# A change to a kernel

A Trainium2 kernel in Tile for eight cores. Each change is traced through the code before it is run; then its result is given, and at the end why.

## The inputs

From the reference program:

~~~python
kernel_name = 'mk_seq_preln_d1_jaxref_r4_a5176c'
~~~

The reference program's inputs, by name, type and shape, before any split over the cores:

~~~text
L0_attn_x: bfloat16 [8, 512, 256]
L0_attn_qw: bfloat16 [256, 256]
L0_attn_qb: bfloat16 [256]
L0_attn_kw: bfloat16 [256, 256]
L0_attn_vw: bfloat16 [256, 256]
L0_attn_vb: bfloat16 [256]
L0_attn_ow: bfloat16 [256, 256]
L0_attn_ob: bfloat16 [256]
L0_attn_lna_w: bfloat16 [256]
L0_attn_lnb_w: bfloat16 [256]
L0_attn_lnc_w: bfloat16 [16]
L0_attn_lnd_w: bfloat16 [16]
L0_attn_lqw: bfloat16 [16, 16]
L0_attn_lqb: bfloat16 [16]
L0_attn_lkw: bfloat16 [16, 16]
L0_attn_lkb: bfloat16 [16]
L0_attn_lvw: bfloat16 [16, 16]
L0_attn_lvb: bfloat16 [16]
L0_ffn_router_weight: bfloat16 [32, 256]
L0_ffn_router_bias: bfloat16 [32]
L0_ffn_gate_w: bfloat16 [32, 128, 256]
L0_ffn_up_w: bfloat16 [32, 128, 256]
L0_ffn_down_w: bfloat16 [32, 256, 128]
L0_ffn_shared_gate_w: bfloat16 [256, 256]
L0_ffn_shared_up_w: bfloat16 [256, 256]
L0_ffn_shared_down_w: bfloat16 [256, 256]
~~~

## The kernel

This version passes the check below. Parts that the changes do not touch are left out, as marked.

~~~python
from concourse import mybir
import concourse.bass as bass
BF = mybir.dt.bfloat16
F32 = mybir.dt.float32
ALU = mybir.AluOpType
ACTF = mybir.ActivationFunctionType
AX = mybir.AxisListType
EPS = 1e-5
def input_shard_spec():
    c8 = ("core_a", "core_b", "hbm")
    return {n: (c8, None, None) for n in ("L0_attn_x", "L0_ffn_gate_w", "L0_ffn_up_w", "L0_ffn_down_w")}
def kernel(tc, ins, outs):
    nc = tc.nc
    V, S, G, T, SP = nc.vector, nc.scalar, nc.gpsimd, nc.tensor, nc.sync
    I = {k.replace("L0_", ""): v for k, v in ins.items()}
    out = outs[0]
    x = I["attn_x"][0]
    groups = [list(range(8))]
    from contextlib import ExitStack
    with ExitStack() as es:
        cp = es.enter_context(tc.tile_pool(name="const", bufs=1))
        wk = es.enter_context(tc.tile_pool(name="work", bufs=1))
        fp = es.enter_context(tc.tile_pool(name="ffn", bufs=5))
        ps = es.enter_context(tc.tile_pool(name="psum", bufs=3, space=bass.MemoryType.PSUM))
        ps3 = es.enter_context(tc.tile_pool(name="psum3", bufs=2, space=bass.MemoryType.PSUM))
        ps1 = es.enter_context(tc.tile_pool(name="psum1", bufs=1, space=bass.MemoryType.PSUM))
        cnt = [0]
        def ct(shape, dt=F32, pool=cp):
            cnt[0] += 1
            return pool.tile(shape, dt, name=f"t{cnt[0]}", tag=f"t{cnt[0]}")
        def psg():
            return ps3.tile([128, 512], F32, name="psg", tag="g")
        def psw():
            return ps1.tile([128, 512], F32, name="psw", tag="w")
        turn = [0]
        def psgb():
            turn[0] += 1
            if turn[0] % 3 == 0:
                return ps1.tile([128, 1024], BF, name="pswb", tag="w")
            return ps3.tile([128, 1024], BF, name="psgb", tag="g")
        def psm():
            return ps.tile([128, 512], F32, name="psm", tag="m")
        def psmb():
            return ps.tile([128, 1024], BF, name="psmb", tag="m")
        I32 = mybir.dt.int32
        ET = mybir.EngineType
        obr = ct([128, 256], BF)
        SP.dma_start(out=obr[:], in_=I["attn_ob"][:].partition_broadcast(128))
        xs = ct([128, 4, 256], BF)
        SP.dma_start(out=xs[:], in_=x.rearrange("(j p) h -> p j h", p=128))
        gn, un, dn = ct([128, 4, 256], BF), ct([128, 4, 256], BF), ct([128, 4, 256], BF)
        SP.dma_start(out=gn[:], in_=I["ffn_gate_w"].rearrange("e i h -> i e h"))
        SP.dma_start(out=un[:], in_=I["ffn_up_w"].rearrange("e i h -> i e h"))
        SP.dma_start(out=dn[:].rearrange("p e (a i) -> p e a i", a=2), in_=I["ffn_down_w"].rearrange("e (p a) i -> p e a i", a=2))
        xa = ct([16, 256], BF)
        S.dma_start(out=xa[:], in_=x[0:16, :])
        rwn = ct([32, 256], BF)
        S.dma_start(out=rwn[:], in_=I["ffn_router_weight"][:, :])
        rbr = ct([128, 32], BF)
        S.dma_start(out=rbr[:], in_=I["ffn_router_bias"][:].partition_broadcast(128))
        nat = {}
        def lnat(n, eng):
            t = ct([128, 2, 256], BF)
            eng.dma_start(out=t[:], in_=I[n].rearrange("(k p) c -> p k c", p=128))
            nat[n] = t
        for n in ("attn_qw", "attn_kw", "attn_vw", "attn_ow", "ffn_shared_gate_w", "ffn_shared_up_w", "ffn_shared_down_w"):
            lnat(n, SP)
        ident = ct([128, 128], BF)
        G.memset(ident[:], 0.0)
        G.affine_select(out=ident[:], in_=ident[:], compare_op=ALU.not_equal, fill=1.0, base=0,
                        pattern=[[-1, 128]], channel_multiplier=1)
        l3 = ct([16, 53], BF)
        for i, n in enumerate(("lqw", "lkw", "lvw")):
            G.dma_start(out=l3[:, i * 16:(i + 1) * 16], in_=I["attn_" + n][:, :])
        for i, n in enumerate(("lqb", "lkb", "lvb", "lnc_w", "lnd_w")):
            G.dma_start(out=l3[:, 48 + i:49 + i], in_=I["attn_" + n][:].unsqueeze(1))
        vr = ct([4, 256], BF)
        for i, n in enumerate(("attn_lna_w", "attn_lnb_w", "attn_qb", "attn_vb")):
            G.dma_start(out=vr[i:i + 1, :], in_=I[n][:].unsqueeze(0))
        mask4 = ct([64, 4], BF)
        G.memset(mask4[:], 1.0)
        G.affine_select(out=mask4[:], in_=mask4[:], compare_op=ALU.is_ge, fill=0.0, base=0,
                        pattern=[[-16, 4]], channel_multiplier=1)
        G.affine_select(out=mask4[:], in_=mask4[:], compare_op=ALU.is_ge, fill=0.0, base=15,
                        pattern=[[16, 4]], channel_multiplier=-1)
        bones = ct([64, 4], BF)
        V.tensor_scalar(bones[:], mask4[:], 1.0 / 16, None, op0=ALU.mult)
        ones = ct([128, 128], BF)
        V.memset(ones[:], 1.0)
        mhalf = ct([128, 4], F32)
        V.memset(mhalf[:], -0.5)
        cmat = ct([64, 4, 16], BF)
        V.scalar_tensor_tensor(
            cmat[:], mask4[:].unsqueeze(2).to_broadcast([64, 4, 16]), -1.0 / 16,
            ident[0:64, 0:64].rearrange("p (h d) -> p h d", h=4), op0=ALU.mult, op1=ALU.add)
        rep = ct([16, 4, 16], BF)
        V.tensor_copy(rep[:], ident[0:16, 0:16].unsqueeze(1).to_broadcast([16, 4, 16]))
        dsel = ct([64, 16], F32)
        V.tensor_reduce(dsel[:], ident[0:64, 0:64].rearrange("p (h d) -> p d h", h=4), axis=AX.X, op=ALU.max)
        id2 = ct([16, 2, 16], BF)
        V.tensor_copy(id2[:], ident[0:16, 0:16].unsqueeze(1).to_broadcast([16, 2, 16]))
        ones16 = ct([16, 128], F32)
        V.memset(ones16[:], 1.0)
# ... lines 104 to 112 left out
        V.memset(kTb[:], 0.0)
        msk4 = mask4[:].unsqueeze(2).to_broadcast([64, 4, 16])
        cm = cmat[:].rearrange("p h d -> p (h d)")
        id64 = ident[0:64, 0:64]
        def rsq(dst, src):
            n = src.shape[-1]
            G.tensor_tensor(dst, src, mhalf[0:src.shape[0], 0:n], op=ALU.pow)
        iof = ct([32, 32], F32)
        G.iota(iof[:], pattern=[[1, 32]], base=0, channel_multiplier=0, allow_small_or_imprecise_dtypes=True)
        ones_f = ct([32, 1], F32)
        V.memset(ones_f[:], 1.0)
        same = ct([32, 8, 2, 2], BF)
        G.affine_select(out=same[:].rearrange("p c g b -> p (c g b)"), in_=ones[0:32, 0:32], compare_op=ALU.is_gt, fill=0.0, base=0,
                        pattern=[[1, 32]], channel_multiplier=-1)
        gsel = ct([32, 2], BF)
        idr = ident[0:32, 0:32].rearrange("p (c g b) -> p g c b", c=8, g=2)
        with nc.allow_low_precision(reason="0/1 sums"):
            for g_ in range(2):
                V.tensor_reduce(gsel[:, g_:g_ + 1], idr[:, g_], axis=AX.XY, op=ALU.max)
        g16 = ct([32, 1], F32)
        V.tensor_scalar(g16[:], gsel[:, 1:2], 16.0, None, op0=ALU.mult)
        for g_ in range(2):
            V.tensor_scalar(same[:, :, g_, :], same[:, :, g_, :], gsel[:, g_:g_ + 1], None, op0=ALU.mult)
        cidx = ct([32, 1], BF)
        ioe = ct([32, 16], F32)
        G.iota(ioe[:], pattern=[[1, 16]], base=0, channel_multiplier=0, allow_small_or_imprecise_dtypes=True)
        ide = ct([32, 8, 2], F32)
        V.tensor_tensor(ide[:], idr[:, 0], idr[:, 1], op=ALU.add)
# ... lines 141 to 144 left out
        dall = ct([16, 8], F32)
        every = [ct([128, 8, 256], BF) for _ in range(4)]
        cc = es.enter_context(tc.collective(replica_groups=groups, shared_outs=[w_[:] for w_ in wall] + [dall[:]] + [e_[:] for e_ in every], sems=7))
        def gather(i, dst, src, pat="R p f -> S p R f"):
            inc = cc.remote_dma_broadcast_einops(dst[:], src[:], remote_sem=cc.sems[i], repeat=pat)
            cc.wait_inc(cc.sems[i], inc, acquire=[dst[:]])
        def own_stream():
            for q in range(2):
                mine = ct([128, 2, 768], BF)
                for b in range(2):
                    p_ = psgb()
                    for m, src in enumerate((gn, un, dn)):
                        for k in range(2):
                            T.transpose(p_[:, m * 256 + k * 128:m * 256 + (k + 1) * 128], src[:, 2 * q + b, k * 128:(k + 1) * 128], ident[:])
                    S.copy(mine[:, b, 0:512], p_[:, 0:512])
                    (S.copy if (q, b) != (0, 1) else V.tensor_copy)(mine[:, b, 512:768].rearrange("p (q a) -> p a q", a=2), p_[:, 512:768].rearrange("p (a q) -> p a q", a=2))
                    yield 0.75
                gather(q, wall[q], mine[:].rearrange("p b f -> p (b f)"))
        def route(lg, P, J, res):
# ... lines 164 to 210 left out
            if J == 1:
                V.scalar_tensor_tensor(s[:], tr[:, :, 0:32], 1e29, s[:], op0=ALU.is_ge, op1=ALU.mult, accum_out=ws[:])
            else:
                V.scalar_tensor_tensor(s[:], tr[:, :, 0:32], 1e29, s[:], op0=ALU.is_ge, op1=ALU.mult)
                yield 0.3
                V.tensor_reduce(ws[:], s[:], axis=AX.X, op=ALU.add)
            yield 0.3
            V.tensor_scalar(ws[:], ws[:], 1e-20, None, op0=ALU.add)
            yield 0.2
            V.reciprocal(ws[:], ws[:])
# ... lines 221 to 225 left out
        def listing(pT, lo, hi, wT_, width, res, lim=0):
            actm = ct([32, 1], F32)
            V.tensor_reduce(actm[:], pT[0:32, lo:hi], axis=AX.X, op=ALU.max)
            S.copy(wT_[:], pT[0:32, 0:width])
            yield 0.25 + 0.001 * width
            act, actf = ct([32, 1], BF), ct([32, 1], F32)
            V.tensor_scalar(act[:], actm[:], 0.0, None, op0=ALU.is_gt)
            V.tensor_scalar(actf[:], actm[:], 0.0, None, op0=ALU.is_gt)
            yield 0.3
            lp_ = psm()
            T.matmul(lp_[0:32, 0:1], lhsT=same[:].rearrange("p c g b -> p (c g b)"), rhs=act[:], start=True, stop=True)
            yield 0.25
            rkc = ct([32, 1], F32)
            V.tensor_tensor(rkc[:], lp_[0:32, 0:1], g16[:], op=ALU.add)
            yield 0.2
            OH = ct([32, 32], BF)
            V.tensor_scalar(OH[:], iof[:], rkc[:, 0:1], actf[:, 0:1], op0=ALU.is_equal, op1=ALU.mult)
            yield 0.35
            lq_ = psm()
            T.matmul(lq_[0:1, 0:32], lhsT=cidx[:], rhs=OH[:], start=True, stop=True)
            T.matmul(lq_[0:1, 32:34], lhsT=act[:], rhs=gsel[:], start=True, stop=True)
            wsp = psm()
            T.matmul(wsp[0:32, 0:width], lhsT=OH[:], rhs=wT_[:], start=True, stop=True)
            yield 0.4
            V.tensor_scalar(res["row"][:, 0:32], lq_[0:1, 0:32], 768.0, None, op0=ALU.mult)
            V.tensor_scalar(res["row"][:, 32:34], lq_[0:1, 32:34], float(lim), None, op0=ALU.max)
            nmx = ct([1, 1], F32)
            V.tensor_reduce(nmx[:], lq_[0:1, 32:34], axis=AX.X, op=ALU.max)
            V.tensor_copy(res["row"][:, 34:35], nmx[:])
            res["nmx"] = nmx
            res.update(wsp=wsp, OH=OH, actf=actf)
        rwT = ct([128, 2, 32], BF)
        xT = ct([128, 2, 512], BF)
        xn = ct([128, 4, 256], BF)
        xnT = [ct([128, 2, 256], BF) for _ in range(2)]
        obc = ct([128, 2], BF)
        cols = ct([128, 2, 4], BF)
        cols4 = ct([64, 4, 4], BF)
        lna, lnb = cols[:, :, 0], cols[:, :, 1]
        qb4, vb4 = cols4[:, :, 2], cols4[:, :, 3]
        row = ct([1, 40], I32)
        rowA = ct([1, 40], I32)
        wdr = nc.dram_tensor("wdr_slots", [32, 512], BF, kind="Internal")
        wb = [ct([128, 8, 256], BF) for _ in range(4)]
        wsl = ct([32, 512], BF)
        acc = [ps1.tile([128, 2, 256], F32, name=f"acc{b}", tag=f"acc{b}") for b in range(2)]
        obr2 = ct([1, 2, 256], BF)
        rb5 = ct([128, 32], F32)
        nat_t = {n: ct([128, 2, 256], BF) for n in nat}
        hA = ct([128, 2, 16], BF)
        ofs = ct([64, 4, 16], BF)
        wbA = ct([128, 512], BF)
        of2 = ct([64, 4, 2, 16], BF)
# ... lines 279 to 283 left out
        U = 10
# ... lines 285 to 289 left out
        def tr_nat(n, q):
            p_ = psgb()
            for ko in range(2):
                for k in range(2):
                    T.transpose(p_[:, k * 256 + ko * 128:k * 256 + (ko + 1) * 128], nat[n][:, ko, k * 128:(k + 1) * 128], ident[:])
            q(nat_t[n][:].rearrange("p k o -> p (k o)"), p_[:, 0:512])
        def main_a():
            for b in (1, 0):
                av = acc[b][:].rearrange("p j h -> p (j h)")
                T.matmul(av, lhsT=ident[:], rhs=xs[:, 2 * b:2 * b + 2, :].rearrange("p j h -> p (j h)"), start=True, stop=False, skip_group_check=True)
                T.matmul(av, lhsT=ones[0:1, :], rhs=obr[0:1, :].unsqueeze(1).to_broadcast([1, 2, 256]), start=False, stop=False, skip_group_check=True)
            for k in range(2):
                xp = psgb()
                for j in range(4):
                    T.transpose(xp[:, j * 128:(j + 1) * 128], xs[:, j, k * 128:(k + 1) * 128], ident[:])
                S.copy(xT[:, k, :], xp[:, 0:512])
            rwp = psmb()
            for k in range(2):
                T.transpose(rwp[:, k * 32:(k + 1) * 32], rwn[:, k * 128:(k + 1) * 128], ident[0:32, 0:32])
            for k in range(2):
                T.transpose(rwp[:, 128 + k * 128:256 + k * 128], obr[:, k * 128:(k + 1) * 128], ident[:])
            sts = [ct([128, 6]) for _ in range(4)]
            for j in (2, 3, 0, 1):
                V.bn_stats(sts[j][:], acc[j // 2][:, j % 2, :])
            for j in (2, 3, 0, 1):
                V.bn_aggr(mv4[:, j, :], sts[j][:])
# ... lines 316 to 318 left out
            v4 = ct([128, 4])
            V.tensor_scalar(v4[:], mv4[:, :, 1], EPS, None, op0=ALU.add)
            rsq(r4[:], v4[:])
            V.tensor_scalar(rb5[:], rbr[:], 0.5, None, op0=ALU.add)
            yield 0.6
            lgp = psm()
            keep["lgp"] = lgp
            for j in range(4):
                for k in range(2):
                    T.matmul(lgp[:, j * 32:(j + 1) * 32], lhsT=xT[:, k, j * 128:(j + 1) * 128], rhs=rwT[:, k, :], start=(k == 0), stop=False)
                for k in range(2):
                    T.matmul(lgp[:, j * 32:(j + 1) * 32], lhsT=obc[:, k:k + 1].to_broadcast([128, 128]), rhs=rwT[:, k, :], start=False, stop=(k == 1))
            for k in range(2):
                T.matmul(lgp[:, 128:160], lhsT=ones[:], rhs=rwT[:, k, :], start=(k == 0), stop=(k == 1))
            yield 0.8
        def main_b():
# ... lines 335 to 346 left out
            def norm_stream():
                for b in (1, 0):
                    for j in (2 * b, 2 * b + 1):
                        S.activation(xn[:, j, :], acc[b][:, j % 2, :], ACTF.Identity, scale=r4[:, j:j + 1], bias=nmr[:, j:j + 1])
                    yield 1.2
                    xp = psgb()
                    for k in range(2):
                        for j in range(2):
                            T.transpose(xp[:, k * 256 + j * 128:k * 256 + (j + 1) * 128], xn[:, 2 * b + j, k * 128:(k + 1) * 128], ident[:])
                    yield 0.5
                    S.copy(xnT[b][:].rearrange("p k t -> p (k t)"), xp[:, 0:512])
                    yield 0.5
            spawn(0.8, norm_stream())
            yield from route(lg[:], 128, 4, res)
            w4 = res["w"]
            p_ = psmb()
            for j in range(4):
                T.transpose(p_[0:32, j * 128:(j + 1) * 128], w4[:, j, :], ident[:])
            yield 0.4
            wTm = ct([32, 512], BF)
            lres = {"row": row}
            yield from listing(p_, 16, 512, wTm, 512, lres, U + 0)
            keep.update(lres)
            S.copy(wsl[:], lres["wsp"][0:32, :])
            SP.dma_start(out=wdr[:, :], in_=wsl[:])
            for c in (0, 2, 1, 3):
                SP.dma_start(out=wb[c][:], in_=wdr[c * 8:(c + 1) * 8, 0:256].partition_broadcast(128))
            yield 0.5
        def diff_stream(o_it):
            df = ct([64, 4, 16], F32)
            V.tensor_tensor(df[:], o_it[1][:], o_it[0][:], op=ALU.subtract)
            yield 0.27
            da = ct([64, 1], F32)
            V.tensor_reduce(da[:], df[:].rearrange("p j t -> p (j t)"), axis=AX.X, op=ALU.add, apply_absolute_value=True)
            yield 0.3
            dp = psm()
            T.matmul(dp[0:16, 0:1], lhsT=dsel[:], rhs=da[:], start=True, stop=True)
            yield 0.4
            dm = ct([16, 1], F32)
            V.tensor_copy(dm[:], dp[0:16, 0:1])
            yield 0.2
            gather(2, dall, dm, "R p f -> S p (R f)")
        brk = ct([128, 1], F32)
        def break_stream():
            dtp = psm()
            T.matmul(dtp[:, 0:8], lhsT=ones16[:], rhs=dall[:], start=True, stop=True)
            yield 0.4
            tot = ct([128, 1], F32)
            V.tensor_reduce(tot[:], dtp[:, 0:8], axis=AX.X, op=ALU.add)
            yield 0.2
            V.tensor_scalar(tot[:], tot[:], 1.0 / (8 * 16 * 512 * 16), None, op0=ALU.mult)
            yield 0.2
            rhsv = ct([128, 1], F32)
# ... lines 400 to 403 left out
        def attn_stream():
            colp = psmb()
            for k in range(2):
                T.transpose(colp[:, k * 4:k * 4 + 4], vr[:, k * 128:(k + 1) * 128], ident[0:4, 0:4])
            for j in range(4):
                T.transpose(colp[0:64, 8 + j * 4:12 + j * 4], vr[:, j * 64:(j + 1) * 64], ident[0:4, 0:4])
            yield 0.3
            V.tensor_copy(cols[:].rearrange("p k c -> p (k c)"), colp[:, 0:8])
            V.tensor_copy(cols4[:].rearrange("p k c -> p (k c)"), colp[0:64, 8:24])
            rp = psm()
            T.matmul(rp[0:64, 0:53], lhsT=rep[:].rearrange("p h d -> p (h d)"), rhs=l3[:], start=True, stop=True)
            st = ct([16, 6])
            V.bn_stats(st[:], xa[:])
            yield 0.5
            mv = ct([16, 2])
            V.bn_aggr(mv[:], st[:])
            lrep = ct([64, 53], F32)
            V.tensor_copy(lrep[:], rp[0:64, 0:53])
# ... lines 422 to 516 left out
            for it in range(3):
# ... lines 518 to 520 left out
                sq = wk.tile([64, 128], BF, name="sq", tag="sq")
                S.activation(sq[:], tp[0:64, 0:128], ACTF.Square, bias=lqbc[:, 0:1])
                tb = wk.tile([64, 128], BF, name="tb", tag="tb")
# ... lines 524 to 532 left out
                vq = wk.tile([128, 4], F32, name="vq", tag="vq")
                V.tensor_scalar(vq[:], lp[:, 64:68], EPS, None, op0=ALU.add)
                rq = wk.tile([128, 4], F32, name="rq", tag="rq")
                rsq(rq[:], vq[:])
                lv = lp[:, 0:64].rearrange("p (h k) -> p h k", h=4)
                mx = wk.tile([128, 4], F32, name="mx", tag="mx")
                V.tensor_reduce(mx[:], lv, axis=AX.X, op=ALU.max)
                yield 0.25
                dd = wk.tile([128, 4, 16], F32, name="dd", tag="dd")
# ... lines 542 to 544 left out
                th = wk.tile([128, 64], F32, name="th", tag="th")
                S.activation(th[:], dd[:].rearrange("p h k -> p (h k)"), ACTF.Tanh, scale=0.5)
                yield 0.75
                bb = wk.tile([128, 64], F32, name="bb", tag="bb")
# ... lines 549 to 552 left out
                ee = wk.tile([128, 4, 16], F32, name="ee", tag="ee")
                V.scalar_tensor_tensor(ee[:].rearrange("p h k -> p (h k)"), th[:], 1.0, bb[:], op0=ALU.add, op1=ALU.mult)
                yield 0.27
                sm = wk.tile([128, 4], F32, name="sm", tag="sm")
# ... lines 557 to 560 left out
                at = wk.tile([128, 4, 16], BF, name="at", tag="at")
# ... lines 562 to 566 left out
                aT = wk.tile([64, 128], BF, name="aT", tag="aT")
# ... lines 568 to 595 left out
            for k in range(2):
                T.matmul(lap[0:32, 0:32], lhsT=obc[:, k:k + 1].to_broadcast([128, 32]), rhs=rwT[:, k, :], start=(k == 0), stop=False)
                T.matmul(lap[0:32, 0:32], lhsT=xaT[:, k, :], rhs=rwT[:, k, :], start=False, stop=False)
            for j in range(4):
                for p in range(2):
                    T.matmul(lap[0:32, 0:32], lhsT=of2[:, j].rearrange("p v t -> p (v t)"), rhs=owr[p][:, j, :], start=False, stop=(j + p == 4))
            for k in range(2):
                T.matmul(lap[0:32, 32:64], lhsT=ones[:, 0:32], rhs=rwT[:, k, :], start=(k == 0), stop=(k == 1))
# ... lines 604 to 610 left out
            vva = ct([32, 1])
            V.tensor_scalar(vva[:], mva[:, 1:2], EPS, None, op0=ALU.add)
            rra = ct([32, 1])
            rsq(rra[:], vva[:])
            sw = ct([32, 32])
            V.tensor_scalar(sw[:], lap[0:32, 32:64], mva[:, 0:1], None, op0=ALU.mult)
            yield 0.3
            lga = ct([32, 1, 32])
            V.tensor_tensor(lga[:, 0, :], lap[0:32, 0:32], sw[:], op=ALU.subtract)
            yield 0.9
            V.tensor_scalar(lga[:, 0, :], lga[:, 0, :], rra[:, 0:1], None, op0=ALU.mult)
            xna = ct([32, 256], BF)
            V.tensor_scalar(xna[:], x1p[0:32, 0:256], mva[:, 0:1], rra[:, 0:1], op0=ALU.subtract, op1=ALU.mult)
            yield 0.3
            res = {}
            yield from route(lga[:], 32, 1, res)
            hp = psmb()
            for k in range(2):
                T.transpose(hp[:, k * 32:(k + 1) * 32], xna[:, k * 128:(k + 1) * 128], ident[0:32, 0:32])
            V.tensor_copy(hT[:].rearrange("p k t -> p (k t)"), hp[:, 0:64])
            wap = psmb()
            T.transpose(wap[0:32, 0:32], res["w"][:, 0, :], ident[0:32, 0:32])
            V.tensor_copy(wv[:], wap[0:32, 0:32])
            yield 0.4
            yield from attn_final()
        def attn_final():
            yield from break_stream()
            h0, h1 = hT[:, :, 0:16], hT[:, :, 16:32]
            hd = ct([128, 2, 16], F32)
            V.tensor_tensor(hd[:], h0, h1, op=ALU.subtract)
            od = ct([64, 4, 16], F32)
            V.tensor_tensor(od[:], of2[:, :, 0], of2[:, :, 1], op=ALU.subtract)
            wd = ct([32, 16], F32)
            V.tensor_tensor(wd[:], wv[:, 0:16], wv[:, 16:32], op=ALU.subtract)
            V.scalar_tensor_tensor(wTa[:], wd[:], brk[0:32, 0:1], wv[:, 16:32], op0=ALU.mult, op1=ALU.add)
            V.scalar_tensor_tensor(xnT[0][:, :, 0:16], hd[:], brk[:, 0:1], h1, op0=ALU.mult, op1=ALU.add)
            V.scalar_tensor_tensor(ofs[:], od[:], brk[0:64, 0:1], of2[:, :, 1], op0=ALU.mult, op1=ALU.add)
            wsa = psm()
            T.matmul(wsa[0:32, 0:16], lhsT=keep["OH"][:], rhs=wTa[:], start=True, stop=True)
            wTs = ct([32, 32, 16], BF)
            V.tensor_tensor(wTs[:], wsa[0:32, 0:16].unsqueeze(1).to_broadcast([32, 32, 16]),
                            ident[0:32, 0:32].unsqueeze(2).to_broadcast([32, 32, 16]), op=ALU.mult)
            for j in range(4):
                T.matmul(acc[0][0:16, 0, :], lhsT=ofs[:, j, :], rhs=owT[:, j, :], start=False, stop=False, skip_group_check=True)
            wbp = psm()
            T.matmul(wbp[:], lhsT=ones[0:32, :], rhs=wTs[:].rearrange("p e t -> p (e t)"), start=True, stop=True)
            for c in range(4):
                V.tensor_copy(wb[c][:, :, 0:16], wbp[:, c * 128:(c + 1) * 128].rearrange("p (e t) -> p e t", e=8))
            flX = ct([32, 1], F32)
            V.tensor_reduce(flX[:], wTa[:], axis=AX.X, op=ALU.max)
            V.tensor_scalar(flN[:], flX[:], 0.0, keep["actf"][:, 0:1], op0=ALU.is_gt, op1=ALU.is_gt)
            anyp = psm()
            T.matmul(anyp[0:1, 0:1], lhsT=flN[:], rhs=ones[0:32, 0:1], start=True, stop=True)
            V.scalar_tensor_tensor(anyr[:], anyp[0:1, 0:1], 20.0, keep["nmx"][:], op0=ALU.mult, op1=ALU.max)
            S.copy(wsl[:, 0:16], wsa[0:32, 0:16])
            yield 0.5
        def qkv_stream():
            for n in ("kw", "qw", "vw"):
                tr_nat("attn_" + n, S.copy)
                yield 0.55
        def owr_stream():
            op_ = psm()
            for j in range(4):
                for k in range(2):
                    T.matmul(op_[0:64, j * 32:(j + 1) * 32], lhsT=nat["attn_ow"][:, k, j * 64:(j + 1) * 64], rhs=rwT[:, k, :], start=(k == 0), stop=(k == 1))
            f32_ = ct([64, 128])
            S.copy(f32_[:], op_[0:64, 0:128])
            G.tensor_copy(owr[0][:].rearrange("p j e -> p (j e)"), f32_[:])
            G.tensor_tensor(owr[1][:].rearrange("p j e -> p (j e)"), f32_[:], owr[0][:].rearrange("p j e -> p (j e)"), op=ALU.subtract)
            xp_ = psmb()
            for k in range(2):
                T.transpose(xp_[:, k * 16:(k + 1) * 16], xa[:, k * 128:(k + 1) * 128], ident[0:16, 0:16])
            S.copy(xaT[:].rearrange("p k (v t) -> p k v t", v=2), xp_[:, 0:32].rearrange("p (k t) -> p k t", k=2).unsqueeze(2).to_broadcast([128, 2, 2, 16]))
            yield 0.5
        def ow_stream():
            owp = psgb()
            for j in range(4):
                for k in range(2):
                    T.transpose(owp[0:64, j * 256 + k * 128:j * 256 + (k + 1) * 128], nat["attn_ow"][:, k, j * 64:(j + 1) * 64], ident[:])
            S.copy(owT[:].rearrange("p j o -> p (j o)"), owp[0:64, :])
            yield 1.0
        def prep_stream():
            for n in ("gate", "up", "down"):
                tr_nat(f"ffn_shared_{n}_w", S.copy)
                yield 0.8
        sgT, suT, sdT = (nat_t[f"ffn_shared_{n}_w"] for n in ("gate", "up", "down"))
        wf = [w_[:].rearrange("p c f -> p (c f)") for w_ in wall]
        why = "a sum of one-hot selected indices below 16, times 768"
        def regs(r0, n, engines=(ET.PE,), hi=15 * 768, from_=None):
            _, vals = nc.values_load_multi_w_load_instructions((from_ or row)[0:1, r0:r0 + n], engines=engines, min_val=0, max_val=hi,
                                                               skip_runtime_bounds_check_because=why)
            return list(vals)
        ENG = (ET.PE, ET.Activation, ET.DVE)
        def gu(gl, ul, b, wbe, n=256, st=None):
            g = psg()
            for k in range(2):
                T.matmul(g[:, 0:n], lhsT=gl(k), rhs=xnT[b][:, k, 0:n], start=(k == 0), stop=(k == 1))
            for k in range(2):
                T.matmul(g[:, 256:256 + n], lhsT=ul(k), rhs=xnT[b][:, k, 0:n], start=(k == 0), stop=(k == 1))
            sg_ = st[0] if st else fp.tile([128, 256], BF, name="sg", tag="sg")
            S.activation(sg_[:, 0:n], g[:, 0:n], ACTF.Silu)
            h1 = st[1] if st else fp.tile([128, 256], BF, name="h1", tag="h1")
            V.tensor_tensor(h1[:, 0:n], sg_[:, 0:n], g[:, 256:256 + n], op=ALU.mult)
            if wbe is None:
                return h1
            if callable(wbe):
                wbe = wbe()
            h2 = st[2] if st else fp.tile([128, 256], BF, name="h2", tag="h2")
            V.tensor_tensor(h2[:, 0:n], h1[:, 0:n], wbe, op=ALU.mult)
            return h2
        def down(h, dl, b):
            for j in range(2):
                T.matmul(acc[b][:, j, :], lhsT=h[:, j * 128:(j + 1) * 128], rhs=dl, start=False, stop=False, skip_group_check=True)
        def wbc(s, b):
            w_ = psw()
            T.matmul(w_[:, 0:256], lhsT=ident[0:32, s:s + 1].to_broadcast([32, 128]), rhs=wsl[:, b * 256:b * 256 + 256], start=True, stop=True)
            o_ = fp.tile([128, 256], BF, name="wbs", tag="wbs")
            S.copy(o_[:], w_[:, 0:256])
            return o_[:]
        LAG = 2
        pend = []
        def flush(n):
            while len(pend) > n:
                down(*pend.pop(0))
        def shared(b):
            sh = lambda t, m: (lambda k: t[:, k, m * 128:(m + 1) * 128])
            for m in range(2):
                pend.append((gu(sh(sgT, m), sh(suT, m), b, None), sdT[:, m, :], b))
                yield 0.5
                flush(LAG)
                yield 0.25
        def slot(q, s, r, b, st=None):
            at_ = lambda o, n: wf[q][:, bass.ds(r + o, n)]
            h = gu(lambda k: at_(k * 128, 128), lambda k: at_(256 + k * 128, 128), b, wb[2 * q + s // 8][:, s % 8, :] if b == 0 and s < U else (lambda: wbc(16 * q + s, b)), st=st)
            return h, at_(512, 256), b
        def group(q, b):
            for s in range(U):
                if s % 4 == 0:
                    rr = regs(16 * q + s, min(4, U - s))
                pend.append(slot(q, s, rr[s % 4], b))
                yield 0.66 if b else 0.52
                flush(LAG)
                yield 0.27
        def loop(rw, q, lo, b, n, col):
            nx = one(rw[0:1, 32 + q:33 + q], 16)
            with tc.For_i(lo, nx, 1) as it_:
                (r,) = regs_at(rw[0:1, bass.ds(it_ + 16 * q, 1)])
                at_ = lambda o, m: wf[q][:, bass.ds(r + o, m)]
                h = gu(lambda k: at_(k * 128, 128), lambda k: at_(256 + k * 128, 128), b, col(it_ + 16 * q), n, fix[0])
                if n == 256:
                    down(h, at_(512, 256), b)
                else:
                    T.matmul(acc[b][0:n, 0, :], lhsT=h[:, 0:n], rhs=at_(512, 256), start=False, stop=False, skip_group_check=True)
        def one(ap, hi):
            return nc.values_load_multi_w_load_instructions(ap, engines=mybir.ALL_ENGINES, min_val=0, max_val=hi, skip_runtime_bounds_check_because="a count of experts")[1][0]
        def wcol(b, n=256, src=None):
            def f_(e):
                w_ = psw()
                T.matmul(w_[:, 0:n], lhsT=ident[0:32, bass.ds(e, 1)].to_broadcast([32, 128]), rhs=(src or wsl)[:, b * 256:b * 256 + n], start=True, stop=True)
                S.copy(fix[1][0][:, 0:n], w_[:, 0:n])
                return fix[1][0][:, 0:n]
            return f_
        def pair(q, b, top):
            with tc.If(top > U):
                rr = regs(16 * q + U, 2)
                for d in [slot(q, U + i, rr[i], b, fix[i]) for i in range(2)]:
                    down(*d)
        def extra_b():
            top = one(row[0:1, 34:35], 16)
            with tc.If(top > U + 0):
                for q in range(2):
                    loop(row, q, U + 0, 1, 256, wcol(1))
        def extra_a():
            top = one(anyr[0:1, 0:1], 1000)
            with tc.If(top > U + 0):
                for q in range(2):
                    loop(row, q, U + 0, 0, 256, wcol(0))
                wX = ct([32, 16], F32)
                V.tensor_scalar(wX[:], wTa[:], flN[:, 0:1], None, op0=ALU.mult)
                wXb = ct([32, 16], BF)
                lres = {"row": rowA}
                for _ in listing(wX, 0, 16, wXb, 16, lres):
                    pass
                wXs = ct([32, 16], BF)
                V.tensor_copy(wXs[:], lres["wsp"][0:32, 0:16])
                for q in range(2):
                    loop(rowA, q, 0, 0, 16, wcol(0, 16, wXs))
        def regs_at(ap):
            return list(nc.values_load_multi_w_load_instructions(ap, engines=(ET.PE,), min_val=0, max_val=15 * 768, skip_runtime_bounds_check_because=why)[1])
        def finish_half(b):
            ov = out.rearrange("r (j p) h -> p r j h", p=128)
            for j in range(2):
                ob_ = ct([128, 256], BF)
                (V.tensor_copy if j else S.copy)(ob_[:], acc[b][:, j, :])
                gather(3 + 2 * b + j, every[2 * b + j], ob_)
                SP.dma_start(out=ov[:, :, 2 * b + j, :], in_=every[2 * b + j][:])
        fix = [[ct([128, 256], BF) for _ in range(3)] for _ in range(2)]
        nq = []
        def ffn_b():
            for q in range(2):
                yield from group(q, 1)
            flush(0)
            extra_b()
            yield from shared(1)
            flush(0)
            finish_half(1)
        def ffn_a():
            for q in range(2):
                yield from group(q, 0)
            flush(0)
            extra_a()
            yield from shared(0)
            flush(0)
            finish_half(0)
        clock = [0.0]
        live = []
        def spawn(dt_, g_):
            live.append([clock[0] + dt_, len(live) + 50, g_])
        def merge(*streams):
            live.extend([t, i, g_] for i, (t, g_) in enumerate(streams))
            while live:
                live.sort(key=lambda v: (v[0], v[1]))
                clock[0] = live[0][0]
                cur = live[0]
                dt_ = next(cur[2], None)
                if dt_ is None:
                    live.remove(cur)
                else:
                    cur[0] += dt_
        def drain(*gs):
            for g_ in gs:
                merge((0.0, g_))
# ... lines 843 to 846 left out
~~~

## The check

Each version is built for the chip and then run in the instruction-level simulator with its race detector on. The run must end, and the outputs must be finite and agree with the reference within bounds. A version can fail by a data race, a semaphore race, a deadlock, NaN or inf, wrong values, a read of memory that it has not written, or a refusal by the build. The simulator fills memory that was never written with NaN and refuses most reads of bytes that still belong to an earlier tile. Tile gives a tile its slot at its first write; tiles of one tag take their slots in the order in which the code first writes them, while other ready work may be reordered; a deadlock over slots is found when the kernel is built.

## Change 1, to the kernel above

~~~diff
--- before.py
+++ after.py
@@ -21,8 +21,8 @@
         cp = es.enter_context(tc.tile_pool(name="const", bufs=1))
         wk = es.enter_context(tc.tile_pool(name="work", bufs=1))
         fp = es.enter_context(tc.tile_pool(name="ffn", bufs=5))
-        ps = es.enter_context(tc.tile_pool(name="psum", bufs=3, space=bass.MemoryType.PSUM))
-        ps3 = es.enter_context(tc.tile_pool(name="psum3", bufs=2, space=bass.MemoryType.PSUM))
+        ps = es.enter_context(tc.tile_pool(name="psum", bufs=4, space=bass.MemoryType.PSUM))
+        ps3 = es.enter_context(tc.tile_pool(name="psum3", bufs=3, space=bass.MemoryType.PSUM))
         ps1 = es.enter_context(tc.tile_pool(name="psum1", bufs=1, space=bass.MemoryType.PSUM))
         cnt = [0]
         def ct(shape, dt=F32, pool=cp):
@@ -35,13 +35,11 @@
         turn = [0]
         def psgb():
             turn[0] += 1
-            if turn[0] % 3 == 0:
-                return ps1.tile([128, 1024], BF, name="pswb", tag="w")
             return ps3.tile([128, 1024], BF, name="psgb", tag="g")
         def psm():
-            return ps.tile([128, 512], F32, name="psm", tag="m")
+            return ps.tile([128, 256], F32, name="psm", tag="m")
         def psmb():
-            return ps.tile([128, 1024], BF, name="psmb", tag="m")
+            return ps.tile([128, 512], BF, name="psmb", tag="m")
         I32 = mybir.dt.int32
         ET = mybir.EngineType
         obr = ct([128, 256], BF)
@@ -69,6 +67,12 @@
         G.memset(ident[:], 0.0)
         G.affine_select(out=ident[:], in_=ident[:], compare_op=ALU.not_equal, fill=1.0, base=0,
                         pattern=[[-1, 128]], channel_multiplier=1)
+        mask4 = ct([64, 4], BF)
+        G.memset(mask4[:], 1.0)
+        G.affine_select(out=mask4[:], in_=mask4[:], compare_op=ALU.is_ge, fill=0.0, base=0,
+                        pattern=[[-16, 4]], channel_multiplier=1)
+        G.affine_select(out=mask4[:], in_=mask4[:], compare_op=ALU.is_ge, fill=0.0, base=15,
+                        pattern=[[16, 4]], channel_multiplier=-1)
         l3 = ct([16, 53], BF)
         for i, n in enumerate(("lqw", "lkw", "lvw")):
             G.dma_start(out=l3[:, i * 16:(i + 1) * 16], in_=I["attn_" + n][:, :])
@@ -77,12 +81,6 @@
         vr = ct([4, 256], BF)
         for i, n in enumerate(("attn_lna_w", "attn_lnb_w", "attn_qb", "attn_vb")):
             G.dma_start(out=vr[i:i + 1, :], in_=I[n][:].unsqueeze(0))
-        mask4 = ct([64, 4], BF)
-        G.memset(mask4[:], 1.0)
-        G.affine_select(out=mask4[:], in_=mask4[:], compare_op=ALU.is_ge, fill=0.0, base=0,
-                        pattern=[[-16, 4]], channel_multiplier=1)
-        G.affine_select(out=mask4[:], in_=mask4[:], compare_op=ALU.is_ge, fill=0.0, base=15,
-                        pattern=[[16, 4]], channel_multiplier=-1)
         bones = ct([64, 4], BF)
         V.tensor_scalar(bones[:], mask4[:], 1.0 / 16, None, op0=ALU.mult)
         ones = ct([128, 128], BF)
@@ -244,7 +242,7 @@
             lq_ = psm()
             T.matmul(lq_[0:1, 0:32], lhsT=cidx[:], rhs=OH[:], start=True, stop=True)
             T.matmul(lq_[0:1, 32:34], lhsT=act[:], rhs=gsel[:], start=True, stop=True)
-            wsp = psm()
+            wsp = psg() if width > 256 else psm()
             T.matmul(wsp[0:32, 0:width], lhsT=OH[:], rhs=wT_[:], start=True, stop=True)
             yield 0.4
             V.tensor_scalar(res["row"][:, 0:32], lq_[0:1, 0:32], 768.0, None, op0=ALU.mult)
@@ -257,7 +255,7 @@
         rwT = ct([128, 2, 32], BF)
         xT = ct([128, 2, 512], BF)
         xn = ct([128, 4, 256], BF)
-        xnT = [ct([128, 2, 256], BF) for _ in range(2)]
+        xnT = [ct([128, 2, 128], BF), ct([128, 2, 384], BF)]
         obc = ct([128, 2], BF)
         cols = ct([128, 2, 4], BF)
         cols4 = ct([64, 4, 4], BF)
@@ -266,7 +264,7 @@
         row = ct([1, 40], I32)
         rowA = ct([1, 40], I32)
         wdr = nc.dram_tensor("wdr_slots", [32, 512], BF, kind="Internal")
-        wb = [ct([128, 8, 256], BF) for _ in range(4)]
+        wb = [ct([128, 8, 128], BF) for _ in range(4)]
         wsl = ct([32, 512], BF)
         acc = [ps1.tile([128, 2, 256], F32, name=f"acc{b}", tag=f"acc{b}") for b in range(2)]
         obr2 = ct([1, 2, 256], BF)
@@ -354,7 +352,12 @@
                         for j in range(2):
                             T.transpose(xp[:, k * 256 + j * 128:k * 256 + (j + 1) * 128], xn[:, 2 * b + j, k * 128:(k + 1) * 128], ident[:])
                     yield 0.5
-                    S.copy(xnT[b][:].rearrange("p k t -> p (k t)"), xp[:, 0:512])
+                    xpv = xp[:, 0:512].rearrange("p (k t) -> p k t", k=2)
+                    if b:
+                        S.copy(xnT[1][:, :, 128:384], xpv)
+                    else:
+                        S.copy(xnT[1][:, :, 0:128], xpv[:, :, 128:256])
+                        S.copy(xnT[0][:], xpv[:, :, 0:128])
                     yield 0.5
             spawn(0.8, norm_stream())
             yield from route(lg[:], 128, 4, res)
@@ -368,9 +371,9 @@
             yield from listing(p_, 16, 512, wTm, 512, lres, U + 0)
             keep.update(lres)
             S.copy(wsl[:], lres["wsp"][0:32, :])
-            SP.dma_start(out=wdr[:, :], in_=wsl[:])
+            SP.dma_start(out=wdr[:, 0:128], in_=wsl[:, 0:128])
             for c in (0, 2, 1, 3):
-                SP.dma_start(out=wb[c][:], in_=wdr[c * 8:(c + 1) * 8, 0:256].partition_broadcast(128))
+                SP.dma_start(out=wb[c][:], in_=wdr[c * 8:(c + 1) * 8, 0:128].partition_broadcast(128))
             yield 0.5
         def diff_stream(o_it):
             df = ct([64, 4, 16], F32)
@@ -652,7 +655,7 @@
                             ident[0:32, 0:32].unsqueeze(2).to_broadcast([32, 32, 16]), op=ALU.mult)
             for j in range(4):
                 T.matmul(acc[0][0:16, 0, :], lhsT=ofs[:, j, :], rhs=owT[:, j, :], start=False, stop=False, skip_group_check=True)
-            wbp = psm()
+            wbp = psg()
             T.matmul(wbp[:], lhsT=ones[0:32, :], rhs=wTs[:].rearrange("p e t -> p (e t)"), start=True, stop=True)
             for c in range(4):
                 V.tensor_copy(wb[c][:, :, 0:16], wbp[:, c * 128:(c + 1) * 128].rearrange("p (e t) -> p e t", e=8))
@@ -701,32 +704,38 @@
                                                                skip_runtime_bounds_check_because=why)
             return list(vals)
         ENG = (ET.PE, ET.Activation, ET.DVE)
-        def gu(gl, ul, b, wbe, n=256, st=None):
+        NB = (128, 384)
+        C0 = (0, 128)
+        def gu(gl, ul, b, wbe, n=None, st=None):
+            n = n or NB[b]
             g = psg()
+            u = psg() if b else g
+            u0 = 0 if b else 128
             for k in range(2):
                 T.matmul(g[:, 0:n], lhsT=gl(k), rhs=xnT[b][:, k, 0:n], start=(k == 0), stop=(k == 1))
-            for k in range(2):
-                T.matmul(g[:, 256:256 + n], lhsT=ul(k), rhs=xnT[b][:, k, 0:n], start=(k == 0), stop=(k == 1))
-            sg_ = st[0] if st else fp.tile([128, 256], BF, name="sg", tag="sg")
+            sg_ = st[0] if st else fp.tile([128, 384], BF, name="sg", tag="sg")
             S.activation(sg_[:, 0:n], g[:, 0:n], ACTF.Silu)
-            h1 = st[1] if st else fp.tile([128, 256], BF, name="h1", tag="h1")
-            V.tensor_tensor(h1[:, 0:n], sg_[:, 0:n], g[:, 256:256 + n], op=ALU.mult)
+            for k in range(2):
+                T.matmul(u[:, u0:u0 + n], lhsT=ul(k), rhs=xnT[b][:, k, 0:n], start=(k == 0), stop=(k == 1))
+            h1 = st[1] if st else fp.tile([128, 384], BF, name="h1", tag="h1")
+            V.tensor_tensor(h1[:, 0:n], sg_[:, 0:n], u[:, u0:u0 + n], op=ALU.mult)
             if wbe is None:
                 return h1
             if callable(wbe):
                 wbe = wbe()
-            h2 = st[2] if st else fp.tile([128, 256], BF, name="h2", tag="h2")
+            h2 = st[2] if st else fp.tile([128, 384], BF, name="h2", tag="h2")
             V.tensor_tensor(h2[:, 0:n], h1[:, 0:n], wbe, op=ALU.mult)
             return h2
         def down(h, dl, b):
-            for j in range(2):
-                T.matmul(acc[b][:, j, :], lhsT=h[:, j * 128:(j + 1) * 128], rhs=dl, start=False, stop=False, skip_group_check=True)
+            for i, j in enumerate((1, 2, 3) if b else (0,)):
+                T.matmul(acc[j // 2][:, j % 2, :], lhsT=h[:, i * 128:(i + 1) * 128], rhs=dl, start=False, stop=False, skip_group_check=True)
         def wbc(s, b):
             w_ = psw()
-            T.matmul(w_[:, 0:256], lhsT=ident[0:32, s:s + 1].to_broadcast([32, 128]), rhs=wsl[:, b * 256:b * 256 + 256], start=True, stop=True)
-            o_ = fp.tile([128, 256], BF, name="wbs", tag="wbs")
-            S.copy(o_[:], w_[:, 0:256])
-            return o_[:]
+            n = NB[b]
+            T.matmul(w_[:, 0:n], lhsT=ident[0:32, s:s + 1].to_broadcast([32, 128]), rhs=wsl[:, C0[b]:C0[b] + n], start=True, stop=True)
+            o_ = fp.tile([128, 384], BF, name="wbs", tag="wbs")
+            S.copy(o_[:, 0:n], w_[:, 0:n])
+            return o_[:, 0:n]
         LAG = 2
         pend = []
         def flush(n):
@@ -748,16 +757,16 @@
                 if s % 4 == 0:
                     rr = regs(16 * q + s, min(4, U - s))
                 pend.append(slot(q, s, rr[s % 4], b))
-                yield 0.66 if b else 0.52
+                yield 0.98 if b else 0.36
                 flush(LAG)
-                yield 0.27
+                yield 0.4 if b else 0.16
         def loop(rw, q, lo, b, n, col):
             nx = one(rw[0:1, 32 + q:33 + q], 16)
             with tc.For_i(lo, nx, 1) as it_:
                 (r,) = regs_at(rw[0:1, bass.ds(it_ + 16 * q, 1)])
                 at_ = lambda o, m: wf[q][:, bass.ds(r + o, m)]
                 h = gu(lambda k: at_(k * 128, 128), lambda k: at_(256 + k * 128, 128), b, col(it_ + 16 * q), n, fix[0])
-                if n == 256:
+                if n >= 128:
                     down(h, at_(512, 256), b)
                 else:
                     T.matmul(acc[b][0:n, 0, :], lhsT=h[:, 0:n], rhs=at_(512, 256), start=False, stop=False, skip_group_check=True)
@@ -766,7 +775,7 @@
         def wcol(b, n=256, src=None):
             def f_(e):
                 w_ = psw()
-                T.matmul(w_[:, 0:n], lhsT=ident[0:32, bass.ds(e, 1)].to_broadcast([32, 128]), rhs=(src or wsl)[:, b * 256:b * 256 + n], start=True, stop=True)
+                T.matmul(w_[:, 0:n], lhsT=ident[0:32, bass.ds(e, 1)].to_broadcast([32, 128]), rhs=(src or wsl)[:, C0[b]:C0[b] + n], start=True, stop=True)
                 S.copy(fix[1][0][:, 0:n], w_[:, 0:n])
                 return fix[1][0][:, 0:n]
             return f_
@@ -779,12 +788,12 @@
             top = one(row[0:1, 34:35], 16)
             with tc.If(top > U + 0):
                 for q in range(2):
-                    loop(row, q, U + 0, 1, 256, wcol(1))
+                    loop(row, q, U + 0, 1, 384, wcol(1, 384))
         def extra_a():
             top = one(anyr[0:1, 0:1], 1000)
             with tc.If(top > U + 0):
                 for q in range(2):
-                    loop(row, q, U + 0, 0, 256, wcol(0))
+                    loop(row, q, U + 0, 0, 128, wcol(0, 128))
                 wX = ct([32, 16], F32)
                 V.tensor_scalar(wX[:], wTa[:], flN[:, 0:1], None, op0=ALU.mult)
                 wXb = ct([32, 16], BF)
@@ -799,12 +808,12 @@
             return list(nc.values_load_multi_w_load_instructions(ap, engines=(ET.PE,), min_val=0, max_val=15 * 768, skip_runtime_bounds_check_because=why)[1])
         def finish_half(b):
             ov = out.rearrange("r (j p) h -> p r j h", p=128)
-            for j in range(2):
+            for j in ((1, 2, 3) if b else (0,)):
                 ob_ = ct([128, 256], BF)
-                (V.tensor_copy if j else S.copy)(ob_[:], acc[b][:, j, :])
-                gather(3 + 2 * b + j, every[2 * b + j], ob_)
-                SP.dma_start(out=ov[:, :, 2 * b + j, :], in_=every[2 * b + j][:])
-        fix = [[ct([128, 256], BF) for _ in range(3)] for _ in range(2)]
+                (V.tensor_copy if j % 2 else S.copy)(ob_[:], acc[j // 2][:, j % 2, :])
+                gather(3 + j, every[j], ob_)
+                SP.dma_start(out=ov[:, :, j, :], in_=every[j][:])
+        fix = [[ct([128, 384], BF) for _ in range(3)] for _ in range(2)]
         nq = []
         def ffn_b():
             for q in range(2):
~~~

### Trace

1. The diff, hunk by hunk.
 - Pools: `psum` (tag m) goes from 3 to 4 slots, `psum3` (tag g) from 2 to 3; `psum1` is unchanged.
 - `psgb()` always takes tag g; `psm` becomes [128,256] F32 and `psmb` [128,512] BF.
 - The `mask4` build moves ahead of the GpSimd DMAs.
 - `wsp` takes `psg()` for width above 256.
 - `xnT` becomes 128 and 384 columns; each `wb` drops to 128 columns per expert.
 - `norm_stream` copies by token ranges; `wdr` traffic shrinks to columns 0:128.
 - `wbp` takes `psg()`.
 - `gu`, `down`, `wbc` split tokens 128/384.
 - `group` delays, `loop`, `wcol`, `extra_*`, `finish_half` and `fix` follow the split.

2. PSUM space. Before: tag m 3 slots, tag g 2, and in `psum1` tags w, acc0, acc1 one each: 3 + 2 + 3 = 8. Each tile was [128,512] F32, [128,1024] BF or [128,2,256] F32, all 2048 bytes per partition. That is 8 × 2048 = 16384 bytes, the whole 16 KiB that the Trainium skill's PSUM page gives a partition, in 8 banks of 2 KiB.

3. After: tag m has 4 slots of 256 × 4 = 1024 bytes (`psmb`: 512 × 2 = 1024). Tag g has 3 slots of 2048, and w, acc0, acc1 are 2048 each. In raw bytes: 4096 + 6144 + 6144 = 16384, an exact fit. Is a slot counted by raw bytes? Tile pads a PSUM tile to one bank, and two live tiles never share a bank. So a 1024-byte slot of tag m still takes 2048. The padded sum is 4 × 2048 + 3 × 2048 + 3 × 2048 = 20480 bytes, 10 banks against 8. It is 4096 bytes over.

4. Can the pools overlap in time and so reuse banks? All three are entered by `es.enter_context` on one ExitStack and stay open to the end. `acc` is live from `main_a` to `finish_half`, and tags m and g are both used by the merged streams. No printed line closes a pool early. Under the padding rule the request does not fit.

5. If two m slots did share a bank, what would follow? The PSUM page says that a first matmul clears written-bits over the whole 2 KiB bank in its quadrants, and that engines collide by bank and quadrant, not by address. `lgp` accumulates four matmuls per 32 columns of its first 128; a `start=True` from another m tile in the other half, placed between them, would drop a partial sum. A VectorE read of one half beside a TensorE write to the other would collide. The bank padding rules out that layout, so this remains a conditional hazard behind step 3.

6. Do the narrower m tiles hold what they are given? `rwp` reaches column 384 of 512, `p_` in `main_b` reaches 512 of 512, `colp` 24, `lgp` 160 of 256, `op_` 128, `hp` 64. `wsp` of width 512 and `wbp[:]` of 512 are moved to `psg()`; width 16 stays in m. The printed uses fit; attention's allocations are partly left out.

7. GpSimd order: `mask4` is now filled before the small DMAs, and `bones` and `cmat` still come after it. Nothing reads it earlier.

8. `xnT`. For b=1 the copy fills `xnT[1][:, :, 128:384]` with tokens 256..511. For b=0, `xpv[:, :, 128:256]` fills 0:128 with tokens 128..255, and `xnT[0]` gets tokens 0..127. Both k planes are covered, 384 and 128 columns. `attn_final` rewrites `xnT[0][:, :, 0:16]`, in range.

9. `wb`: `wdr[:, 0:128]` is written from `wsl[:, 0:128]`, and only `0:128` is read back. `slot` with b=0 gives [128,128], matching n=128. For b=1, `wbc` uses `C0[1]=128`, n=384: columns 128..511 of `wsl`, exactly to its end.

10. `gu`, b=0: g 0:128, Silu, then u in g 128:256 with `start=True`. That clears bits, not data, and the g group has stopped. ScalarE's read and the later TensorE write are on one tile, so Tile orders them. For b=1: g and u each hold 384 × 4 = 1536 bytes, within a bank. The first trip writes g, then u; trips 0, 5 and 9 behave alike, taking two of three g slots each time. VectorE's `h1` reads `sg_` from SBUF and one PSUM input, u, which respects the one-PSUM-input limit.

11. `down`: b=1 gives i=0,1,2 to j=1,2,3, so `acc[0][:,1]`, `acc[1][:,0]`, `acc[1][:,1]`; the last slice of h is 256:384. b=0 gives `acc[0][:,0]`. Both `acc` banks are seeded whole in `main_a`, so later matmuls add. `finish_half(1)` reads `acc[0][:,1,:]`; any accesses to j=0 in that bank are serialized within the tensor.

12. Semaphores: `gather(3 + j, ...)` gives 4, 5, 6 and then 3, the same set as before and within `sems=7`; 0, 1 and 2 stay with `wall` and `dall`. Each index is used once.

13. Loops: `extra_b` passes n=384 to `gu` and `wcol(1, 384)`; `fix` is 384 wide. `extra_a` passes 128; the 16-wide loop still takes the else branch. Shapes agree.

14. SBUF: the four `wb` tiles save 8192 bytes. `fp` grows 5 slots × 4 tags × 256 = 5120, `fix` grows 6 × 256 = 1536, and `xnT` is even at 2048. No growth.

15. Forecast. The token split, indices, weights and semaphores close in the printed lines. The pool sizes do not: with every PSUM slot a bank, 4 + 3 + 3 = 10 slots are asked of 8 banks, and this is met at build time before any data moves. Lost partial sums or collisions from shared banks come second, and only if half-bank slots were allowed. The expected result is a refusal for lack of PSUM space.

Verdict before the run: the build refuses it (chance of passing: 27 in 100).

### Result

The version was refused by the build.

~~~text
ValueError: Not enough space for pool "psum1" with 6 kb per partition, max_allocated=0 in MemoryType.PSUM. There was 1 banks left
Pool allocated at kernel.py:33
~~~

## Trying a fix

Step 3 of the trace found it. Each PSUM slot takes a whole bank, so `psum` with `bufs=4` and `psum3` with `bufs=3` take 7 of 8 banks. That leaves the "1 banks left" of the message, while `psum1` needs "6 kb", three banks for w, acc0 and acc1. Tags m and g must share five.

~~~diff
--- before.py
+++ after.py
@@ -22,6 +22,6 @@
         wk = es.enter_context(tc.tile_pool(name="work", bufs=1))
         fp = es.enter_context(tc.tile_pool(name="ffn", bufs=5))
-        ps = es.enter_context(tc.tile_pool(name="psum", bufs=4, space=bass.MemoryType.PSUM))
-        ps3 = es.enter_context(tc.tile_pool(name="psum3", bufs=3, space=bass.MemoryType.PSUM))
+        ps = es.enter_context(tc.tile_pool(name="psum", bufs=3, space=bass.MemoryType.PSUM))
+        ps3 = es.enter_context(tc.tile_pool(name="psum3", bufs=2, space=bass.MemoryType.PSUM))
         ps1 = es.enter_context(tc.tile_pool(name="psum1", bufs=1, space=bass.MemoryType.PSUM))
         cnt = [0]
~~~

The pools now ask for 3 + 2 + 3 = 8 banks, an exact fit. The new risk is a slot deadlock in tag g, which now also carries every `psgb()`, `wsp` and `wbp`. In `gu` the Silu that frees `g` comes before the first write of `u`, so outside the `tc.If` blocks one free slot suffices even there. Tag m keeps its earlier count and loses two users. Attention's left-out lines may hold g tiles longer, and a wrong value in the token split could still show. Chance of passing: 80 in 100.

The patched version passed the check.

The run confirms that eight padded banks suffice and that no slot deadlock arises with two g slots; the patched version was not run on a chip. The patch cures the fault and keeps the token split, but gives up the added slot of each tag. The narrower `psm` and `psmb` stay and save no bank, and `psw()` alone now uses tag w. The forecast's remark on attention's left-out lines was a guess.

## Why change 1 failed

The rule comes from Tile's allocation: a PSUM tile is padded to one bank, so the narrower `psm` and `psmb` tiles cost as much as full ones and cannot pay for added slots. Dropping tag w from `psgb()` freed nothing either, because `psw()` still allocates it. Before the change the slot counts 3 + 2 + 3 kept the sum at 8.

On a chip. The build refuses this version, so no program exists and nothing reaches a chip.

The trace in hindsight. Steps 3 and 4 decided it, and they hold: slots are padded, and one ExitStack keeps all the pools open. The question of step 3 is settled by the message, since half-bank slots would have left more than one bank. That also disposes of step 5's conditional hazard of two m tiles in one bank; the patched version allocates whole banks as well.

Step 6 noted that attention's allocations are partly left out; the patched version built and passed with them. Step 10 counts two of three g slots for `gu`; in the patched version there are two in all. The split into 128 and 384 tokens, traced in steps 8 to 13, stands unchanged in the patched version.

To carry over. When an edit adds slots to PSUM pools and shrinks their tiles to pay for it, and each tile fits in one 2 KiB bank, count banks as the sum of slots over all tags of all open pools, each slot padded to a whole 2 KiB bank, and check that every tag meant to be freed has lost all its users.
